# A change to a kernel

A Trainium2 kernel in raw Bass. Each change is traced through the code before it is run; then its result is given, and at the end why.

## The inputs

The reference program's inputs, by name, type and shape:

~~~text
x: float32 [3125, 128]
src: int32 [103125]
dst: int32 [103125]
edge_attr_16: float32 [103125, 16]
edge_weight: float32 [103125]
L0_gnn_W1: float32 [128, 128]
L0_gnn_b1: float32 [128]
L0_gnn_W2: float32 [128, 128]
L0_gnn_b2: float32 [128]
L0_gnn_eps: float32 []
L1_gnn_W1: float32 [128, 128]
L1_gnn_b1: float32 [128]
L1_gnn_W2: float32 [128, 128]
L1_gnn_b2: float32 [128]
L2_gnn_W1: float32 [128, 128]
L2_gnn_att_src1: float32 [8, 16]
L2_gnn_att_dst1: float32 [8, 16]
L2_gnn_b1: float32 [128]
L2_gnn_W2: float32 [128, 128]
L2_gnn_att_src2: float32 [1, 128]
L2_gnn_att_dst2: float32 [1, 128]
L2_gnn_b2: float32 [128]
L3_gnn_Ws: float32 [5, 128, 128]
L3_gnn_bs: float32 [5, 128]
L3_gnn_ews: float32 [5, 128, 16]
L3_gnn_ebs: float32 [5, 128]
~~~

## The kernel

This version passes the check below. Parts that the changes do not touch are left out, as marked.

~~~python
from contextlib import ExitStack, contextmanager
import concourse.bass as bass
from concourse import mybir
F32 = mybir.dt.float32
BF16 = mybir.dt.bfloat16
I16 = mybir.dt.int16
I32 = mybir.dt.int32
ALU = mybir.AluOpType
ACT = mybir.ActivationFunctionType
AX_X = mybir.AxisListType.X
P = 128
N_NODES = 3125
N_EDGES = 103125
D = 128
# ... lines 15 to 18 left out
STRIPS = TILES // STRIP
# ... lines 20 to 60 left out
    def __init__(self, eng, sem, before=0):
        self.eng, self.sem, self.n, self.before = eng, sem, 0, before
# ... lines 63 to 82 left out
def edge_tables(nc, a, k):
    with ExitStack() as ctx:
# ... lines 85 to 107 left out
        with nc.Block() as block:
# ... lines 109 to 137 left out
            def _(dve):
# ... lines 139 to 166 left out
                for i, (n, h) in enumerate([(n, h) for n in names for h in (0, 1)]):
# ... lines 168 to 174 left out
            def _(pe):
# ... lines 176 to 185 left out
                for i, (n, h) in enumerate([(n, h) for n in names for h in (0, 1)]):
# ... lines 187 to 191 left out
def build_counts(nc, a, k):
    with ExitStack() as ctx:
# ... lines 194 to 216 left out
        with nc.Block() as block:
# ... lines 218 to 318 left out
            def _(pe):
# ... lines 320 to 322 left out
                def group(t, c, first):
                    for q in range(CPG):
                        begins = first and q == 0
# ... lines 326 to 359 left out
def gin_nodes(nc, a, k, parts):
    with ExitStack() as ctx:
# ... lines 362 to 378 left out
        with nc.Block() as block:
            @block.sync
            def _(sp):
                def load_x(i):
                    sp.dma_start(x[:, i % 2], strip_of(a["x"], i)).then_inc(x_in[i % 2], 16)
                def load_sums(i):
                    sp.dma_start(sums[:, :, :], strip_of(k.sums_dram.rearrange("t p f -> (t p) f"), i)
                                 ).then_inc(sums_in, 16)
                load_x(0)
                load_sums(0)
                sp.dma_start(eps[:, :], a["eps"].partition_broadcast(P)).then_inc(consts, 16)
                sp.dma_start(w1[:, :], a["w1_0"]).then_inc(consts, 16)
                sp.dma_start(w2[:, :], a["w2_0"]).then_inc(consts, 16)
                with nc.allow_non_contiguous_dma(reason="one value per partition"):
                    sp.dma_start(b1[:, :], a["b1_0"].rearrange("(d a) -> d a", a=1)).then_inc(consts, 16)
                sp.dma_start(b2[:, :], a["b2_0"].partition_broadcast(P)).then_inc(consts, 16)
                load_x(1)
                for i in range(STRIPS):
                    if i + 1 < STRIPS:
                        sp.wait_ge(turned, i + 1)
                        sp.wait_ge(rdeg_ready, i + 1)
                        load_sums(i + 1)
                    sp.wait_ge(eT_ready, i + 1)
                    sp.dma_start(k.edgeT[:, i * SW:(i + 1) * SW], eT[:, :]).then_inc(e_stored, 16)
                    if i + 2 < STRIPS:
                        sp.wait_ge(added, i + 1)
                        load_x(i + 2)
                    sp.wait_ge(normed, i + 1)
                    sp.dma_start(strip_of(k.x1, i), out[:, :, :]).then_inc(stored, 16)
                sp.wait_ge(stored, 16 * STRIPS)
                sp.wait_ge(e_stored, 16 * STRIPS)
            @block.gpsimd
            def _(pool):
                for i in range(STRIPS):
                    pool.wait_ge(normed, i + 1)
                    split_strip(pool, split, out, rest, parts, i)
            @block.vector
            def _(dve):
                def start(i):
                    dve.wait_ge(sums_in, i * 16 + 16)
                    dve.wait_ge(x_in[i % 2], (i // 2 + 1) * 16)
                    if i:
                        dve.wait_ge(turned, i)
                    dve.scalar_tensor_tensor(out=v[:, :, :], in0=x[:, i % 2], scalar=eps[:, :],
                                             in1=sums[:, :, 0:D], op0=ALU.mult, op1=ALU.add)
                    dve.tensor_scalar(sums[:, :, AGG - 1:AGG], sums[:, :, AGG - 1:AGG], 1.0, None,
                                      ALU.add).then_inc(v_ready, 1)
                    dve.wait_ge(v_ready, i + 1)
                    dve.reciprocal(k.rdeg[:, i * STRIP:(i + 1) * STRIP],
                                   sums[:, :, AGG - 1:AGG].rearrange("p t f -> p (t f)")).then_inc(rdeg_ready, 1)
                def finish(i):
                    link = Chain(dve, chain, i * (NORM_LINKS + 1))
                    dve.wait_ge(o_ready, i + 1)
                    if i:
                        dve.wait_ge(normed, i)
                    link(dve.tensor_tensor(y[:, :, :], pO[:, 0:SW].rearrange("p (t f) -> p t f", f=D),
                                           mid(b2[:, :], STRIP), ALU.add))
                    dve.scalar_tensor_tensor(out=y[:, :, :], in0=y[:, :, :], scalar=0.0, in1=x[:, i % 2],
                                             op0=ALU.max, op1=ALU.add).then_inc(added, 1)
                    dve.wait_ge(added, i + 1)
                    def act_link(ins):
                        ins.then_inc(var, 1)
                        dve.wait_ge(std, i + 1)
                    if i:
                        dve.wait_ge(stored, i * 16)
                        dve.wait_ge(split, i * SPLIT_STEPS)
                    normalize(link, act_link, dve, y[:, :, :], sq[:, :, :], st, out[:, :, :]).then_inc(normed, 1)
                dve.wait_ge(consts, 16 * 5)
                dve.tensor_scalar(eps[:, :], eps[:, :], 1.0, None, ALU.add).then_inc(one_eps, 1)
                dve.wait_ge(one_eps, 1)
                start(0)
                for i in range(STRIPS):
                    if i + 1 < STRIPS:
                        start(i + 1)
                    finish(i)
            @block.scalar
            def _(act):
                def turn_out(i):
                    act.wait_ge(turned, i + 1)
                    if i:
                        act.wait_ge(h_ready, i)
                    nc.scalar.activation(vT[:, :], pV[:, 0:SW], ACT.Copy).then_inc(vT_ready, 1)
                    if i:
# ... lines 462 to 475 stand in the diff
            def _(pe):
                def turn(i):
                    pe.wait_ge(v_ready, i + 1)
                    if i:
                        pe.wait_ge(vT_ready, i)
                        pe.wait_ge(eT_ready, i)
                    for c in range(STRIP):
                        pe.transpose(pV[:, c * P:(c + 1) * P], v[:, c, :], k.ident[:, :])
                    for c in range(STRIP):
                        ins = pe.transpose(pE[0:FE + 1, c * P:(c + 1) * P], sums[:, c, D:AGG], k.ident[:, :])
                    ins.then_inc(turned, 1)
                pe.wait_ge(consts, 16 * 5)
                turn(0)
                for i in range(STRIPS):
                    pe.wait_ge(vT_ready, i + 1)
                    if i:
                        pe.wait_ge(hT_ready, i)
                    for lo, hi in halves(SW):
                        ins = pe.matmul(pH[:, lo:hi], w1[:, :], vT[:, lo:hi], start=True, stop=True)
                    ins.then_inc(h_ready, 1)
                    if i + 1 < STRIPS:
                        turn(i + 1)
                    pe.wait_ge(hT_ready, i + 1)
                    if i:
                        pe.wait_ge(added, i)
                    for c in range(STRIP):
                        ins = pe.matmul(pO[:, c * P:(c + 1) * P], hT[:, c * P:(c + 1) * P], w2[:, :],
                                        start=True, stop=True)
                    ins.then_inc(o_ready, 1)
SPLIT_STEPS = 4
def split_strip(pool, done, x, rest, parts, i):
    link = Chain(pool, done, i * SPLIT_STEPS)
    at = slice(i * STRIP, (i + 1) * STRIP)
    link(pool.tensor_copy(parts[:, 0, at, :], x[:, :, :]))
    link(pool.tensor_tensor(rest[:, :, :], x[:, :, :], parts[:, 0, at, :], ALU.subtract))
    link(pool.tensor_copy(parts[:, 1, at, :], rest[:, :, :]))
    link(pool.tensor_tensor(parts[:, 2, at, :], rest[:, :, :], parts[:, 1, at, :], ALU.subtract))
    assert link.n == SPLIT_STEPS
def aggregate_strip(pe, pA, k, parts, i, features_ready=None, edge_terms=None):
    for lo, _ in halves(SW):
        pe.matmul(pA[:, lo:lo + 1], k.zeros[:, 0:P], k.zeros[:, 0:1], start=True, stop=False,
                  skip_group_check=True)
    with pe.Fori(0, STRIPS) as s:
        if features_ready:
            features_ready(s)
        for t in range(STRIP):
            for part in range(3):
                for lo, hi in halves(SW):
                    ins = pe.matmul(pA[:, lo:hi],
                                    parts[:, part, bass.ds(s * STRIP + t, 1), :].rearrange("p a f -> p (a f)"),
                                    k.C[:, bass.ds(s * STRIP + t, 1), bass.ds(i * SW + lo, hi - lo)]
                                    .rearrange("p a n -> p (a n)"),
                                    start=False, stop=False, skip_group_check=True)
    if edge_terms:
        edge_terms()
    return pe.matmul(pA[:, 0:1], k.zeros[:, 0:P], k.zeros[:, 0:1], start=False, stop=True,
                     skip_group_check=True)
def mean_layer(nc, a, k, parts):
    with ExitStack() as ctx:
        m = Memory(nc, ctx, "mean")
        wT = m.sb("wT", [P, 2, D], F32)
        b1, b2 = m.sb("b1", [P, 1], F32), m.sb("b2", [P, D], F32)
        rdeg = m.sb("rdeg", [P, NP], F32)
        ones = m.sb("ones", [P, P], BF16)
        x, y, sq, out = (m.sb(n, [P, STRIP, D], F32) for n in ("x", "y", "sq", "out"))
        w = sq[:, 0:2, :]
        aggT, hT = m.sb("aggT", [P, SW], F32), m.sb("hT", [P, SW], F32)
        st = m.sb("st", [P, 3, STRIP], F32)
        banks = m.ps("banks", [P, 8, BANK])
        pA = [banks[:, 2 * n:2 * n + 2, :].rearrange("p b n -> p (b n)") for n in (0, 1)]
        pB, pC = (banks[:, n:n + 2, :].rearrange("p b n -> p (b n)") for n in (4, 6))
        consts, loaded, w_turned, w_ready = (m.sem(n) for n in ("consts", "loaded", "w_turned", "w_ready"))
        ones_set, deg, deg_out, rdeg_ready = (m.sem(n) for n in ("ones_set", "deg", "deg_out", "rdeg_ready"))
        agg, aggT_ready, p1, hT_ready, p2, added = (
            m.sem(n) for n in ("agg", "aggT_ready", "p1", "hT_ready", "p2", "added"))
        chain, var, std, normed, stored = (m.sem(n) for n in ("chain", "var", "std", "normed", "stored"))
        with nc.Block() as block:
            @block.sync
            def _(sp):
                for j in (0, 1):
                    sp.dma_start(w[:, j, :], a[f"w{j + 1}_1"]).then_inc(consts, 16)
                with nc.allow_non_contiguous_dma(reason="one value per partition"):
                    sp.dma_start(b1[:, :], a["b1_1"].rearrange("(d a) -> d a", a=1)).then_inc(consts, 16)
                sp.dma_start(b2[:, :], a["b2_1"].partition_broadcast(P)).then_inc(consts, 16)
                sp.dma_start(x[:, :, :], strip_of(k.x1, 0)).then_inc(loaded, 16)
                for i in range(STRIPS):
                    if i + 1 < STRIPS:
                        sp.wait_ge(added, i + 1)
                        sp.dma_start(x[:, :, :], strip_of(k.x1, i + 1)).then_inc(loaded, 16)
                    sp.wait_ge(normed, i + 1)
                    sp.dma_start(strip_of(k.x2, i), out[:, :, :]).then_inc(stored, 16)
                sp.wait_ge(stored, 16 * STRIPS)
            @block.vector
            def _(dve):
                def mean(i):
                    dve.wait_ge(agg, i + 1)
                    if i:
                        dve.wait_ge(p1, i)
                    dve.tensor_tensor(aggT[:, :], pA[i % 2][:, 0:SW], rdeg[:, i * SW:(i + 1) * SW],
                                      ALU.mult).then_inc(aggT_ready, 1)
                def finish(i):
                    link = Chain(dve, chain, i * (1 + NORM_LINKS))
                    dve.wait_ge(p2, i + 1)
                    if i:
                        dve.wait_ge(normed, i)
                    dve.wait_ge(loaded, i * 16 + 16)
                    link(dve.tensor_tensor(y[:, :, :], pC[:, 0:SW].rearrange("p (t f) -> p t f", f=D),
                                           mid(b2[:, :], STRIP), ALU.add))
                    dve.tensor_tensor(y[:, :, :], y[:, :, :], x[:, :, :], ALU.add).then_inc(added, 1)
                    dve.wait_ge(added, i + 1)
                    def act_link(ins):
                        ins.then_inc(var, 1)
# ... lines 588 to 630 left out
            def _(pe):
# ... lines 632 to 648 left out
                def first(i):
# ... lines 650 to 663 left out
                for i in range(STRIPS):
# ... lines 665 to 667 left out
                    if i:
                        first(i - 1)
                        second(i - 1)
                first(STRIPS - 1)
                second(STRIPS - 1)
def gat_linear(nc, a, k, g):
    heads, hc = g.heads, D // g.heads
    with ExitStack() as ctx:
# ... lines 676 to 686 left out
        with nc.Block() as block:
            @block.sync
            def _(sp):
# ... lines 690 to 695 left out
                for j, n in enumerate(("att_src", "att_dst")):
# ... lines 697 to 708 left out
            def _(act):
                def turn_out(i):
                    act.wait_ge(turned, i + 1)
                    if i > 1:
                        act.wait_ge(xh, i - 1)
                    nc.scalar.activation(xT[:, i % 2, :], pT[:, i % 2, 0:SW], ACT.Copy).then_inc(xT_ready, 1)
                act.wait_ge(ones_set, 1)
                turn_out(0)
                for i in range(STRIPS):
                    if i + 1 < STRIPS:
                        turn_out(i + 1)
# ... lines 720 to 743 left out
            def _(pe):
                def turn(i):
                    pe.wait_ge(loaded[i % 2], (i // 2 + 1) * 16)
                    if i > 1:
                        pe.wait_ge(xT_ready, i - 1)
                    for c in range(STRIP):
                        ins = pe.transpose(pT[:, i % 2, c * P:(c + 1) * P], x[:, i % 2, c, :], k.ident[:, :])
                    ins.then_inc(turned, 1)
                turn(0)
                pe.wait_ge(consts, 16 * 3)
                for i in range(STRIPS):
                    if i + 1 < STRIPS:
                        turn(i + 1)
# ... lines 757 to 764 left out
def store_rows(nc, k, g, shares, tag, path):
    heads = g.heads
    with ExitStack() as ctx:
# ... lines 768 to 771 left out
        with nc.Block() as block:
            @block.tensor
            def _(pe):
                with on_path(pe, k, path):
                    for i, (j, _) in enumerate(shares):
# ... lines 777 to 788 left out
            def _(sp):
                with on_path(sp, k, path):
                    for i, (_, dram) in enumerate(shares):
# ... lines 792 to 794 left out
def gat_max(nc, k, g):
    heads = g.heads
    with ExitStack() as ctx:
# ... lines 798 to 805 left out
        with nc.Block() as block:
# ... lines 807 to 814 left out
            def _(act):
                with on_path(act, k, True):
                    act.wait_ge(bias_set, 1)
                    def mask(n, t, slot):
                        nc.scalar.activation(far[:, slot, :], k.C[:, bass.ds(t, 1), :].rearrange("p a n -> p (a n)"),
# ... lines 820 to 832 left out
            def _(dve):
                with on_path(dve, k, True):
# ... lines 835 to 837 left out
                    def greatest(n, h, t, slot):
# ... lines 839 to 841 left out
                        dve.tensor_tensor_reduce(scratch[:, :], row[:, :], far[:, slot, :], 1.0, -BIG,
# ... lines 843 to 867 left out
def source_bound(nc, k, g):
    with ExitStack() as ctx:
# ... lines 870 to 876 left out
        with nc.Block() as block:
            @block.vector
            def _(dve):
# ... lines 880 to 890 left out
                for j, scale in enumerate((1.0, SLOPE, -1.0, -SLOPE)):
# ... lines 892 to 901 left out
def turn_counts(nc, k, tag, wide_only=False):
    with ExitStack() as ctx:
# ... lines 904 to 912 left out
        def each_row(eng, n, fn):
            fn(0, n * STRIP, 0, n * STRIP + 1)
            with eng.Fori(0, STRIP // 2) as u:
                for r in (1, 2):
                    fn(u * 2 + r, u * 2 + (n * STRIP + r), r % 2, u * 2 + (n * STRIP + r))
        with nc.Block() as block:
            @block.vector
            def _(dve):
                with on_path(dve, k, path):
                    dve.tensor_copy(identb[:, :], k.ident[:, :]).then_inc(made, 1)
                    dve.sem_inc(upper, 1)
                    dve.sem_inc(d_put, 1)
                    for n, (x, y) in enumerate(pairs):
                        def row(r, step, slot, free):
                            dve.wait_ge(turned, step + 1)
                            dve.tensor_copy(k.C[:, y * STRIP:(y + 1) * STRIP, bass.ds((r + x * STRIP) * P, P)],
                                            pI[:, 2 * slot, 0:SW].rearrange("p (c n) -> p c n", n=P)
                                            ).then_inc(upper, 1)
                        each_row(dve, n, row)
                    with dve.Fori(0, STRIPS) as x:
                        dve.wait_ge(d_turned, x + 1)
                        for r in range(STRIP):
                            ins = dve.tensor_copy(k.C[:, bass.ds(x * STRIP + r, 1), bass.ds(x * SW, SW)]
                                                  .rearrange("p a n -> p (a n)"), pI[:, r, 0:SW])
                        ins.then_inc(d_put, 1)
            @block.scalar
            def _(act):
                with on_path(act, k, path):
                    act.sem_inc(lower, 1)
                    for n, (x, y) in enumerate(pairs):
                        def row(r, step, slot, free):
                            act.wait_ge(turned, step + 1)
                            nc.scalar.activation(k.C[:, bass.ds(r + x * STRIP, 1), y * SW:(y + 1) * SW]
                                                 .rearrange("p a n -> p (a n)"), pI[:, 2 * slot + 1, 0:SW],
                                                 ACT.Copy).then_inc(lower, 1)
                        each_row(act, n, row)
            @block.tensor
            def _(pe):
                with on_path(pe, k, path):
                    pe.wait_ge(made, 1)
                    for n, (x, y) in enumerate(pairs):
                        def row(r, step, slot, free):
                            pe.wait_ge(upper, free)
                            pe.wait_ge(lower, free)
                            for c in range(STRIP):
                                pe.transpose(pI[:, 2 * slot, c * P:(c + 1) * P],
                                             block_of(r + x * STRIP, y * STRIP + c), identb[:, :])
                            for c in range(STRIP):
                                ins = pe.transpose(pI[:, 2 * slot + 1, c * P:(c + 1) * P],
                                                   block_of(y * STRIP + c, r + x * STRIP), identb[:, :])
                            ins.then_inc(turned, 1)
                        each_row(pe, n, row)
                    pe.wait_ge(upper, len(pairs) * STRIP + 1)
                    pe.wait_ge(lower, len(pairs) * STRIP + 1)
                    with pe.Fori(0, STRIPS) as x:
                        pe.wait_ge(d_put, x + 1)
                        for r in range(STRIP):
                            for c in range(STRIP):
                                ins = pe.transpose(pI[:, r, c * P:(c + 1) * P],
                                                   block_of(x * STRIP + c, x * STRIP + r), identb[:, :])
                        ins.then_inc(d_turned, 1)
def gat_sums(nc, k, g, path):
    heads, w1 = g.heads, D // g.heads + 1
    per_bank = min(STRIP, BANK // w1)
    SLOTS = 5
    assert TILES % SLOTS == 0
    with ExitStack() as ctx:
        m = Memory(nc, ctx, f"sum{g.n}")
        tab = m.sb("tab", [P, TILES, w1], F32)
        shares = m.sb("shares", [P, 2, 2, SW], F32)
        e = m.sb("e", [P, SLOTS, 2, SW], F32)
        sums = m.sb("sums", [P, STRIP, w1], F32)
        acc = m.ps("acc", [P, 2, 2 * BANK])
        tab_in, stored = m.sem("tab_in"), m.sem("stored")
        shares_in = [[m.sem(f"shares_in{s}{x}") for x in (0, 1)] for s in (0, 1)]
        exps, larger, weights, steps_done, acc_ready, acc_out = (
            m.sem(n) for n in ("exps", "larger", "weights", "steps_done", "acc_ready", "acc_out"))
        def acc_tile(slot, c):
            at = (c // per_bank) * BANK + (c % per_bank) * w1
            return acc[:, slot, at:at + w1]
# ... lines 993 to 1000 stand in the diff
            @block.sync
            def _(sp):
                with on_path(sp, k, path):
                    def store(h, j):
                        sp.wait_ge(acc_out, h * STRIPS + (j + 2))
                        sp.dma_start(g.sums[:, j * STRIP:(j + 1) * STRIP, bass.ds(h * w1, w1)],
                                     sums[:, :, :]).then_inc(stored, 16)
                    with sp.Fori(0, heads) as h:
                        sp.wait_ge(steps_done, h * (STRIPS * TILES) + SLOTS)
                        sp.dma_start(tab[:, :, :], g.table[:, :, bass.ds(h * w1, w1)]).then_inc(tab_in, 16)
                        for j in range(STRIPS):
                            if j > 1:
                                sp.wait_ge(exps, h * (STRIPS * TILES) + (j - 1) * TILES)
                            for x in (0, 1):
                                row = g.dst_rows[x][bass.ds(h, 1), j * SW:(j + 1) * SW].rearrange("a n -> (a n)")
                                sp.dma_start(shares[:, j % 2, x, :], row.partition_broadcast(P)
                                             ).then_inc(shares_in[j % 2][x], 16)
                            if j:
                                store(h, j - 1)
                        store(h, STRIPS - 1)
                    sp.wait_ge(stored, 16 * heads * STRIPS)
            @block.scalar
            def _(act):
                with on_path(act, k, path):
                    with act.Fori(0, heads) as h:
                        for j in range(STRIPS):
                            for x in (0, 1):
                                act.wait_ge(shares_in[j % 2][x], loads(h, j))
                            act.nop(nofuse=True)
                            def step(n, s, slot):
                                act.wait_ge(steps_done, n + 1)
                                act.nop(nofuse=True)
                                for x, term in ((0, 0), (1, 4)):
# ... lines 1034 to 1055 stand in the diff
                            for c in range(0, STRIP, per_bank):
                                c1 = min(STRIP, c + per_bank)
                                at = c // per_bank * BANK
                                ins = dve.tensor_copy(
                                    sums[:, c:c1, :],
                                    acc[:, j % 2, at:at + (c1 - c) * w1].rearrange("p (t c) -> p t c", c=w1))
                            ins.then_inc(acc_out, 1)
                        dve.wait_ge(stored, h * (16 * STRIPS) + 16 * STRIPS)
            @block.tensor
            def _(pe):
                with on_path(pe, k, path):
                    pe.sem_inc(steps_done, SLOTS)
                    pe.sem_inc(acc_out, 1)
                    with pe.Fori(0, heads) as h:
                        pe.wait_ge(tab_in, h * 16 + 16)
                        for j in range(STRIPS):
                            if j != 1:
                                pe.wait_ge(acc_out, h * STRIPS + max(1, j))
                            for x in range(-(-STRIP // per_bank)):
                                pe.matmul(acc[:, j % 2, x * BANK:x * BANK + 1], k.zeros[:, :], k.zeros[:, 0:1],
                                          start=True, stop=False, skip_group_check=True)
                            def step(n, s, slot):
                                pe.wait_ge(weights, n + 1)
                                for c in range(STRIP):
                                    ins = pe.matmul(acc_tile(j % 2, c), e[:, slot, 0, c * P:(c + 1) * P],
# ... lines 1081 to 1087 stand in the diff
    heads, w1 = g.heads, D // g.heads + 1
    rows = 2 * 3 * w1
    GROUP = 2 * CB // P
    groups = [(n * GROUP, min(GROUP, TILES - n * GROUP)) for n in range(-(-TILES // GROUP))]
    with ExitStack() as ctx:
        m = Memory(nc, ctx, "branch")
        row = m.sb("row", [P, CW], F32)
        sign = m.sb("sign", [P, 2, CW], BF16)
        v = m.sb("v", [P, TILES, 4, 3, w1], BF16)
        rest = m.sb("rest", [P, V_PARTS[0][1], 2, w1], F32)
        tab = m.sb("tab", [P, TILES, w1], F32)
        src_part = m.sb("src_part", [P, 2, TILES * heads], F32)
        cols = sign[:, :, :].rearrange("p s n -> p (s n)").bitcast(F32)
        pick = m.sb("pick", [P, 2, w1], F32)
        prod = m.sb("prod", [P, GROUP, 2, w1], F32)
        sums = m.sb("sums", [P, TILES, w1], F32)
        acc = m.ps("acc", [P, CBANKS, BANK])
        turn_bank = m.ps("turn", [P, BANK])
        turn = [bank[:, 0:GROUP * 2 * w1].rearrange("p (t x c) -> p t x c", x=2, c=w1)
                for bank in (turn_bank, acc[:, 0, :])]
        row_in, tab_in, stored = [m.sem(f"row_in{x}") for x in (0, 1)], m.sem("tab_in"), m.sem("stored")
        exps, parts_ready, pick_ready, v_chain, v_ready = (
            m.sem(n) for n in ("exps", "parts_ready", "pick_ready", "v_chain", "v_ready"))
        signs, signed, halves_done = m.sem("signs"), m.sem("signed"), m.sem("halves_done")
        acc_ready, act_out, dve_out, turned, prods, added = (
            m.sem(n) for n in ("acc_ready", "act_out", "dve_out", "turned", "prods", "added"))
        periods = (TILES - 1) // PERIOD
        head_signs = 2 * (TILES - periods)
        assert 1 + periods * PERIOD == TILES and PERIOD % 2 == 0
        def each_tile(eng, h, fn):
            first = h * (2 * TILES)
            fn(first, h * head_signs, 0, 0, first + (2 * TILES - 1), None)
            with eng.Fori(0, periods) as u:
                for j in range(PERIOD):
                    n = first + u * (2 * PERIOD) + 2 * (1 + j)
                    by_act = h * head_signs + u * (2 * PERIOD - 2) + 2 * (1 + j - (j > DIRECT))
                    fn(n, by_act, u * PERIOD + (1 + j), (1 + j) % 2, n + (2 * TILES - 3), j)
        with nc.Block() as block:
            @block.sync
            def _(sp):
                with on_path(sp, k, False):
                    def load(h):
                        sp.wait_ge(v_ready, h * len(V_PARTS) + 1)
                        sp.dma_start(tab[:, :, :], g.table[:, :, bass.ds(h * w1, w1)]).then_inc(tab_in, 16)
                        for x, (lo, hi) in enumerate(HALVES):
                            sp.wait_ge(signs, h * head_signs + (x + 1))
                            sp.wait_ge(signed, h * (2 * TILES) + 2)
                            sp.dma_start(row[:, lo * CB:hi * CB], g.dst_row[bass.ds(h, 1), lo * CB:hi * CB]
                                         .rearrange("a n -> (a n)").partition_broadcast(P)).then_inc(row_in[x], 16)
                    def store(h):
                        sp.wait_ge(added, (h + 1) * len(groups))
                        sp.dma_start(g.sums[:, :, bass.ds(h * w1, w1)], sums[:, :, :]).then_inc(stored, 16)
                    sp.sem_inc(stored, 16)
                    load(0)
                    with sp.Fori(1, heads) as h:
                        load(h)
                        store(h - 1)
                    store(heads - 1)
                    sp.wait_ge(stored, 16 * heads + 16)
            @block.gpsimd
            def _(pool):
                with on_path(pool, k, False):
                    pool.sem_inc(v_ready, 1)
                    pool.wait_ge(parts_ready, 2)
                    with pool.Fori(0, heads) as h:
                        link = Chain(pool, v_chain, h * (len(V_PARTS) * 8))
                        pool.wait_ge(tab_in, h * 16 + 16)
                        for n, (lo, hi) in enumerate(V_PARTS):
                            pool.wait_ge(halves_done, h * (2 * TILES) + 2 * hi)
                            r = rest[:, 0:hi - lo]
                            for x in (0, 1):
                                share = src_part[:, x, :].rearrange("p (t h) -> p t h", h=heads)[:, lo:hi, bass.ds(h, 1)]
                                link(pool.tensor_tensor(r[:, :, x, :], tab[:, lo:hi, :],
                                                        share.broadcast_to([P, hi - lo, w1]), ALU.mult))
                            for part in (0, 1):
                                pool.nop(nofuse=True)
                                link(pool.tensor_copy(v[:, lo:hi, 0:2, part, :], r))
                                link(pool.tensor_tensor(r, r, v[:, lo:hi, 0:2, part, :], ALU.subtract))
                            pool.nop(nofuse=True)
                            link(pool.tensor_copy(v[:, lo:hi, 0:2, 2, :], r))
# ... lines 1168 to 1176 left out
            def _(act):
                with on_path(act, k, False):
# ... lines 1179 to 1183 left out
                    with act.Fori(0, heads) as h:
                        for x in (0, 1):
                            act.wait_ge(row_in[x], h * 16 + 16)
                        def step(n, by_act, s, slot, free, j):
                            if j == DIRECT:
                                return
                            if j == 0:
                                act.wait_ge(turned, h * len(groups) + len(groups))
                            for x, (lo, hi) in enumerate(HALVES):
                                if j is None:
                                    act.wait_ge(turned, h * len(groups) + (x + 1))
                                act.wait_ge(halves_done, free + x)
                                act.nop(nofuse=True)
                                nc.scalar.activation(sign[:, slot, lo * CB:hi * CB], row[:, lo * CB:hi * CB], ACT.Sign,
                                                     bias=g.att[:, 0, bass.ds(s * heads + h, 1)]).then_inc(signs, 1)
                        each_tile(act, h, step)
# ... lines 1200 to 1203 left out
            def _(dve):
                with on_path(dve, k, False):
# ... lines 1206 to 1216 left out
                    with dve.Fori(0, heads) as h:
                        for x in (0, 1):
                            dve.wait_ge(row_in[x], h * 16 + 16)
                        def step(n, by_act, s, slot, free, j):
                            for x, (lo, hi) in enumerate(HALVES):
                                if j == DIRECT:
                                    dve.wait_ge(halves_done, free + x)
                                    dve.nop(nofuse=True)
                                    dve.scalar_tensor_tensor(
                                        out=sign[:, slot, lo * CB:hi * CB], in0=row[:, lo * CB:hi * CB],
                                        scalar=g.att[:, 4, bass.ds(s * heads + h, 1)],
                                        in1=k.C[:, bass.ds(s, 1), lo * CB:hi * CB].rearrange("p a n -> p (a n)"),
                                        op0=ALU.is_gt, op1=ALU.mult).then_inc(signed, 1)
                                    continue
                                dve.wait_ge(signs, by_act + (x + 3))
                                dve.tensor_tensor(sign[:, slot, lo * CB:hi * CB], sign[:, slot, lo * CB:hi * CB],
                                                  k.C[:, bass.ds(s, 1), lo * CB:hi * CB].rearrange("p a n -> p (a n)"),
                                                  ALU.mult).then_inc(signed, 1)
                        each_tile(dve, h, step)
# ... lines 1236 to 1240 left out
                        for n, (t, size) in enumerate(groups):
                            dve.wait_ge(turned, h * len(groups) + (n + 1 + len(groups)))
                            shares = g.att[:, 2:4, :].rearrange("p x (t h) -> p t x h", h=heads)
                            dve.tensor_tensor(prod[:, 0:size], turn[n % 2][:, 0:size],
# ... lines 1245 to 1251 left out
            def _(pe):
                with on_path(pe, k, False):
# ... lines 1254 to 1256 left out
                    with pe.Fori(0, heads) as h:
# ... lines 1258 to 1260 left out
                        def tile(s, slot):
                            values = v[:, bass.ds(s, 1), :, :, :].rearrange("p a x r c -> p (a x r c)")
                            for x, half_banks in enumerate(HALVES):
# ... lines 1264 to 1268 left out
                                for b in range(*half_banks):
                                    ins = pe.matmul(acc[0:rows, b, 0:CB], values[:, rows:2 * rows],
                                                    sign[:, slot, b * CB:(b + 1) * CB],
                                                    start=False, stop=False, skip_group_check=True)
                                ins.then_inc(halves_done, 1)
                        for n, (lo, hi) in enumerate(V_PARTS):
# ... lines 1275 to 1284 left out
                        for n, (t, size) in enumerate(groups):
# ... lines 1286 to 1291 left out
                            for c in range(size):
                                lo, hi = (t + c) * P, min((t + c + 1) * P, CW)
                                ins = pe.matmul(turn[n % 2][0:hi - lo, c, :, :], cols[0:rows, lo:hi],
# ... lines 1295 to 1297 left out
def gat_nodes(nc, a, k, g, parts):
    heads, hc, first = g.heads, D // g.heads, g.n == 1
    with ExitStack() as ctx:
# ... lines 1301 to 1310 left out
        with nc.Block() as block:
            @block.sync
            def _(sp):
                def load(i):
# ... lines 1315 to 1317 left out
                    if not first:
# ... lines 1319 to 1336 left out
            def _(act):
                for i in range(STRIPS):
                    act.wait_ge(to_act, i + 1)
                    if first:
# ... lines 1341 to 1344 left out
            def _(dve):
                links = 3 if first else 3 + NORM_LINKS
                dve.wait_ge(consts, 16)
                for i in range(STRIPS):
# ... lines 1349 to 1357 left out
                    if first:
# ... lines 1359 to 1368 left out
                    if i > 1:
                        dve.wait_ge(stored[i % 2], i // 2 * 16)
                        if not first:
                            dve.wait_ge(split, (i - 1) * SPLIT_STEPS)
                    if first:
# ... lines 1374 to 1380 left out
def sage_layers(nc, a, k, out_dram, first_parts):
    with ExitStack() as ctx:
# ... lines 1383 to 1404 left out
        def layers(eng, fn):
            with eng.Fori(0, LAYERS // 2) as u:
                fn(u * 2, 0, False)
                fn(u * 2 + 1, 1, False)
            fn(LAYERS - 1, 0, True)
# ... lines 1410 to 1543 left out
def attention_sums(nc, a, k, n, heads, x_dram, out_dram):
# ... lines 1545 to 1553 left out
    with ExitStack() as ctx:
# ... lines 1555 to 1562 left out
        turn_counts(nc, k, f"turn{n}", wide_only=n == 2)
# ... lines 1564 to 1640 left out
~~~

## The check

Each version is built for the chip and then run in the instruction-level simulator with its race detector on. The run must end, and the outputs must be finite and agree with the reference within bounds. A version can fail by a data race, a semaphore race, a deadlock, NaN or inf, wrong values, a read of memory that it has not written, or a refusal by the build. The simulator fills memory that was never written with NaN and refuses most reads of bytes that still belong to an earlier tile.

## Change 1, to the kernel above

~~~diff
--- before.py
+++ after.py
@@ -462,14 +462,18 @@
                         act.wait_ge(e_stored, i * 16)
                     nc.scalar.activation(eT[:, :], pE[0:FE + 1, 0:SW], ACT.Copy).then_inc(eT_ready, 1)
                 act.wait_ge(consts, 16 * 5)
-                turn_out(0)
-                for i in range(STRIPS):
+                def hidden(i):
                     act.wait_ge(h_ready, i + 1)
                     if i:
                         act.wait_ge(o_ready, i)
                     nc.scalar.activation(hT[:, :], pH[:, 0:SW], ACT.Relu, bias=b1[:, :]).then_inc(hT_ready, 1)
                     if i + 1 < STRIPS:
                         turn_out(i + 1)
+                turn_out(0)
+                hidden(0)
+                for i in range(STRIPS):
+                    if i + 1 < STRIPS:
+                        hidden(i + 1)
                     act.wait_ge(var, i + 1)
                     nc.scalar.activation(st[:, 2, :], st[:, 1, :], ACT.Sqrt).then_inc(std, 1)
             @block.tensor
@@ -993,8 +997,10 @@
         def each_step(eng, fn, h, j):
             first = h * (STRIPS * TILES) + j * TILES
             with eng.Fori(0, TILES // SLOTS) as u:
-                for s in range(SLOTS):
-                    fn(first + u * SLOTS + s, u * SLOTS + s, s)
+                for s in range(SLOTS + len(fn) - 1):
+                    for lag, f in enumerate(fn):
+                        if 0 <= s - lag < SLOTS:
+                            f(first + u * SLOTS + (s - lag), u * SLOTS + (s - lag), s - lag)
         def loads(h, j):
             return (h * (3 - j % 2) + (j // 2 + 1)) * 16
         with nc.Block() as block:
@@ -1034,22 +1040,23 @@
                                     ins = nc.scalar.activation(e[:, slot, x, :], shares[:, j % 2, x, :], ACT.Exp,
                                                                bias=g.att[:, term, bass.ds(s * heads + h, 1)])
                                 ins.then_inc(exps, 1)
-                            each_step(act, step, h, j)
+                            each_step(act, [step], h, j)
             @block.vector
             def _(dve):
                 with on_path(dve, k, path):
                     with dve.Fori(0, heads) as h:
                         for j in range(STRIPS):
-                            def step(n, s, slot):
+                            def greater(n, s, slot):
                                 dve.wait_ge(exps, n + 1)
                                 dve.tensor_tensor(e[:, slot, 0, :], e[:, slot, 0, :], e[:, slot, 1, :],
                                                   ALU.max).then_inc(larger, 1)
+                            def weight(n, s, slot):
                                 dve.wait_ge(larger, n + 1)
                                 dve.scalar_tensor_tensor(
                                     out=e[:, slot, 0, :], in0=e[:, slot, 0, :], scalar=BIG,
                                     in1=k.C[:, bass.ds(s, 1), j * SW:(j + 1) * SW].rearrange("p a n -> p (a n)"),
                                     op0=ALU.min, op1=ALU.mult).then_inc(weights, 1)
-                            each_step(dve, step, h, j)
+                            each_step(dve, [greater, weight], h, j)
                             dve.wait_ge(acc_ready, h * STRIPS + (j + 1))
                             if j:
                                 dve.wait_ge(stored, h * (16 * STRIPS) + 16 * j)
@@ -1081,7 +1088,7 @@
                                                     tab[:, bass.ds(s, 1), :].rearrange("p a c -> p (a c)"),
                                                     start=False, stop=False, skip_group_check=True)
                                 ins.then_inc(steps_done, 1)
-                            each_step(pe, step, h, j)
+                            each_step(pe, [step], h, j)
                             pe.matmul(acc[:, j % 2, 0:1], k.zeros[:, :], k.zeros[:, 0:1], start=False, stop=True,
                                       skip_group_check=True).then_inc(acc_ready, 1)
 def branch_sums(nc, k, g):
~~~

### Trace

1. The hunks, in order.
 - gin_nodes, ACT stream: the `h_ready`/`o_ready` waits, the Relu into `hT` and `turn_out(i + 1)` become `hidden(i)`. The order becomes `turn_out(0)`, `hidden(0)`, then per trip `hidden(i + 1)` ahead of `wait_ge(var, i + 1)` and the Sqrt that increments `std`. Touched: `vT`, `eT`, `hT`, `pV`, `pE`, `pH`, `st`.
 - gat_sums, `each_step`: `fn` becomes a list; function number `lag` runs `lag` positions later inside one trip of SLOTS = 5.
 - gat_sums, ACT call: `[step]`.
 - gat_sums, DVE: `step` splits into `greater` (`exps`, `larger`) and `weight` (`larger`, `weights`), on `e[:, slot]`.
 - gat_sums, PE call: `[step]`.

2. Sizes for hunk 1. The lines that set STRIP and TILES are left out. 3125 nodes at 128 per tile need 25 tiles, and `assert TILES % SLOTS == 0` agrees with 25. `pO[:, 0:SW]` holds a strip of STRIP*128 fp32 values in two banks of 512, so STRIP is at most 8. With STRIPS = TILES / STRIP, STRIP is 5 or 1 and STRIPS is 5 or 25. Either way STRIPS is at least 3.

3. New ACT order in gin_nodes, by hand:
 - `turn_out(0)`: waits `turned` >= 1; vT_ready becomes 1, eT_ready 1.
 - `hidden(0)`: waits `h_ready` >= 1; hT_ready becomes 1; then `turn_out(1)`: `turned` >= 2, `h_ready` >= 1, and `e_stored` >= 16.
 - trip i = 0: `hidden(1)`: `h_ready` >= 2, `o_ready` >= 1; hT_ready becomes 2; since 2 < STRIPS, `turn_out(2)`: `turned` >= 3, `h_ready` >= 2.
 - only then `wait_ge(var, 1)`, Sqrt, std becomes 1.
 In the old order `var` >= 1 came directly after `turn_out(1)`, so std 1 required only `turned` >= 2. Question: can `turned` reach 3 before std reaches 1?

4. Who makes `turned` = 3. `turned` is incremented once per `turn(i)` on PE. `turn(0)` gives 1, loop trip 0 calls `turn(1)` for 2, loop trip 1 calls `turn(2)` for 3. `turn(2)` starts with `pe.wait_ge(v_ready, i + 1)`, that is `v_ready` >= 3. Its other waits, `vT_ready` >= 2 and `eT_ready` >= 2, are met by `turn_out(1)`.

5. Who makes `v_ready` = 3. In `start(i)` only the `tensor_scalar` on `sums` carries `.then_inc(v_ready, 1)`; the `scalar_tensor_tensor` ahead of it has no increment. One per start, so 3 needs `start(2)`. The DVE program is `start(0)`, then trip 0: `start(1)`, `finish(0)`, then trip 1: `start(2)`, `finish(1)`. Hence `start(2)` comes after all of `finish(0)`, and the queue is in order; the Trainium skill describes the VectorE queue as strict FIFO.

6. What `finish(0)` waits on. It passes `act_link` to `normalize`; `act_link` does `ins.then_inc(var, 1)` and then `dve.wait_ge(std, i + 1)`, `std` >= 1 for i = 0. The body of `normalize` is left out, but the printed gin_nodes lines have no other producer of `var`, and the ACT stream waits on `var`, so the passing version must call `act_link`. Only the ACT Sqrt increments `std`.

7. The circle closes:
 - ACT stands in `turn_out(2)` at `turned` >= 3 (value 2), with the Sqrt for strip 0 behind it.
 - PE stands in `turn(2)` at `v_ready` >= 3 (value 2).
 - DVE stands in `finish(0)` at `std` >= 1 (value 0), with `start(2)` behind it.
 Question: could anything be earlier than this and rescue it? `o_ready` 1 for `hidden(1)` comes from PE trip 0 after `hT_ready` 1, which is available. `h_ready` 2 comes from PE trip 1 with `vT_ready` >= 2 and `hT_ready` >= 1, also available. So the three engines do reach these points. SP first stands in trip 0 at `normed` >= 1, which finish(0) never gives; Pool also waits on `normed`. Neither SP nor Pool increments `turned`, `v_ready` or `std`. No schedule escapes, as all three waits are fixed by program order.

8. Check that the old code had no such circle, so that the counting is sound. There std 1 sat after `turn_out(1)`, which needs `turned` 2, `v_ready` 2, `start(1)`; that precedes `finish(0)` on DVE. The slack was exactly one strip, and moving `hidden(i + 1)` with its inner `turn_out(i + 2)` ahead uses one more.

9. Data in hunk 1, briefly. `hT` is rewritten by `hidden(1)` after `o_ready` >= 1, which PE's last `pO` matmul of strip 0 gives, so that overwrite is ordered. `vT` rewritten by `turn_out(2)` is behind `h_ready` >= 2. The moved accesses keep their waits; only the order of waits fails.

10. gat_sums, DVE sequence for one trip: `range(6)`. s = 0: greater 0. s = 1: greater 1, weight 0. s = 2: greater 2, weight 1. s = 4: greater 4, weight 3. s = 5: weight 4 only, as `0 <= 5 - 0 < 5` is false. Every slot gets both, and the pipeline drains inside the trip. Indices use `s - lag`, so `n`, tile and slot agree.

11. Semaphores there: greater n raises `larger` to n + 1; `weight` waits for n + 1 with its own operand produced by that increment. `weights` rises in step order, so PE's `wait_ge(weights, n + 1)` keeps its meaning. Could `greater(n + 1)` block `weight(n)` for ever? It needs `exps` >= n + 2, thus ACT's `steps_done` >= n + 2. With the seed of SLOTS = 5, that needs only n - 3 real PE steps, all of which have earlier weights. No circle.

12. Slot reuse: ACT rewrites slot n mod 5 only after PE's step n - 5, itself behind weight n - 5. `greater(n + 1)` and `weight(n)` touch different slots. For ACT and PE, `len(fn)` is 1 and the sequence is the old one. Operands and dtypes are unchanged, so legality is too.

13. Weighing: gat_sums holds. gin_nodes has a three-engine circular wait at the first strip, met on every schedule. It comes before any output is stored from that layer. No race or wrong value is met on the way. The forecast is that the run will stop in a deadlock among ACT (`turned` 3), PE (`v_ready` 3) and DVE (`std` 1).

Verdict before the run: it deadlocks (chance of passing: 2 in 100).

### Result

The version deadlocked.

~~~text
DeadlockException: Deadlock detected!
simulate(): machine quiescent with 11 timeline(s) still parked — deadlock:
  Core 0: DVE waits for ACT, ACT waits for PE, PE waits for DVE.
  The program has branches, so an instruction said to be still to come may never run.
  Core 0: DVE is stuck at I-1259 (Reciprocal, kernel.py:357): gin_std (Sem116) is 0 and must be >= 1. ACT I-1397 (Activation, kernel.py:478) would add 1, but comes 4 instructions after I-1392, where ACT is stuck; 4 more instructions would add to it.
  Core 0: ACT is stuck at I-1392 (EventSemaphore, just before kernel.py:460): gin_turned (Sem108) is 2 and must be >= 3. PE I-1477 (Matmult, kernel.py:489) would add 1, but comes 10 instructions after I-1467, where PE is stuck; 2 more instructions would add to it.
  Core 0: PE is stuck at I-1467 (EventSemaphore, just before kernel.py:487): gin_v_ready (Sem107) is 2 and must be >= 3. DVE I-1266 (TensorScalarPtr, kernel.py:424) would add 1, but comes 4 instructions after I-1259, where DVE is stuck; 2 more instructions would ad
~~~

## Trying a fix

Step 7 found this circle: `gin_std` 0 of 1 (DVE), `gin_turned` 2 of 3 (ACT), `gin_v_ready` 2 of 3 (PE); the last line is cut. The repair must put `turn_out(i + 2)` behind strip i's Sqrt, while the Relu of `hidden(i + 1)` stays ahead.

~~~diff
--- before.py
+++ after.py
@@ -468,8 +468,7 @@
                         act.wait_ge(o_ready, i)
                     nc.scalar.activation(hT[:, :], pH[:, 0:SW], ACT.Relu, bias=b1[:, :]).then_inc(hT_ready, 1)
-                    if i + 1 < STRIPS:
-                        turn_out(i + 1)
                 turn_out(0)
                 hidden(0)
+                turn_out(1)
                 for i in range(STRIPS):
                     if i + 1 < STRIPS:
@@ -477,4 +476,6 @@
                     act.wait_ge(var, i + 1)
                     nc.scalar.activation(st[:, 2, :], st[:, 1, :], ACT.Sqrt).then_inc(std, 1)
+                    if i + 2 < STRIPS:
+                        turn_out(i + 2)
             @block.tensor
             def _(pe):
~~~

`std` 1 now needs only `turned` 2 on ACT, so `finish(0)` can end and `start(2)` can give `v_ready` 3. `hidden(i + 1)` needs `h_ready` i + 2 and `o_ready` i + 1, both reachable after `turn_out(i + 1)` and the Sqrt of strip i - 1. Each function keeps its waits, and each runs STRIPS times. The remaining risk is a fault in the split steps of `gat_sums`, which this run never reached; there `larger` rises in DVE order. Chance of passing: 90 in 100.

The patched version passed the check.

The run confirms the repair in the simulator; it was not run on a chip. The patch cures the fault. It gives up one part of the change: `turn_out(i + 2)` no longer precedes strip i's Sqrt, while the Relu still does. The forecast says of `gat_sums`, "which this run never reached"; the lines that order the layers are left out, so that was a guess. No run tested the `gat_sums` hunks alone, so they are not proven separately.

## Why change 1 failed

The rule comes from the code: each engine's program order and its semaphore counts. A wait may not precede an increment on which, through the other engines' queues, its own producer depends.

In the kernel before the change the last `turn_out` ahead of the first Sqrt was `turn_out(1)`, which needs `start(1)`, and DVE runs `start(1)` ahead of `finish(0)`. After the change it was `turn_out(2)`, which needs `start(2)`, and DVE runs that only after `finish(0)`, which waits for the Sqrt.

A chip would hang too, since the Trainium skill's page on debugging hangs lists unsatisfiable semaphore waits as a cause, and these waits are the kernel's own.

The trace in hindsight. The forecast before the change was run was right. Step 7 decided it, built on steps 3 to 6.

Step 13 is false in "It comes before any output is stored from that layer". `turn_out(1)` waits for `e_stored` >= 16, so strip 0 of `k.edgeT` has been stored; nothing of `k.x1` has, because `normed` stays 0.

Step 6 inferred from left-out lines that `normalize` calls `act_link`; the message settles this, with DVE stuck on the semaphore that `act_link` waits for. Step 2 inferred the strip count; the circle needs only at least 3 strips.

Steps 10 to 12 cleared the `gat_sums` edit. The failing run stopped in `gin_nodes`, but the patched version keeps that edit and passed.

To carry over. When a software-pipelined helper is moved ahead of a semaphore increment on one engine, list every wait nested inside it and follow each count through the other engines' program order, to see whether its producer is queued behind that same increment.
